# A change to a kernel

A Trainium2 kernel in raw Bass. Each change is traced through the code before it is run; then its result is given, and at the end why.

## The inputs

From the reference program:

~~~python
kernel_name = 'mk_adj_preln_d4_adj_r2_f6c5da'
~~~

The reference program's inputs, by name, type and shape:

~~~text
x: float32 [8, 1024, 128]
adj: int32 [8, 1024, 1024]
L0_gnn_W: float32 [256, 128]
L0_gnn_b: float32 [128]
L1_gnn_W: float32 [128, 128]
L1_gnn_a: float32 [256, 1]
L2_gnn_W: float32 [128, 128]
L2_gnn_a: float32 [1, 256]
L3_gnn_w_rel1: float32 [2, 128, 128]
L3_gnn_w_root1: float32 [128, 128]
L3_gnn_b1: float32 [128]
L3_gnn_w_rel2: float32 [2, 128, 128]
L3_gnn_w_root2: float32 [128, 128]
L3_gnn_b2: float32 [128]
~~~

## The kernel

This version passes the check below. Lines that stand in the diff are not repeated here, as marked.

~~~python
from contextlib import ExitStack
import concourse.bass as bass
from concourse import mybir
ALU = mybir.AluOpType
ACT = mybir.ActivationFunctionType
AX_X = mybir.AxisListType.X
F32 = mybir.dt.float32
F16 = mybir.dt.float16
BF16 = mybir.dt.bfloat16
I32 = mybir.dt.int32
U32 = mybir.dt.uint32
P = 128
EPS = 1e-5
# ... lines 14 to 19 stand in the diff
              L3_gnn_w_rel1, L3_gnn_w_root1, L3_gnn_b1, L3_gnn_w_rel2, L3_gnn_w_root2, L3_gnn_b2, out):
    B, N, C = x.shape
    T = N // P
    ROUNDS = -(-SAMPLES // 8)
    assert C == P and T == 8
    with ExitStack() as ctx:
        def sb(name, shape, dt):
            return ctx.enter_context(nc.sbuf_tensor(name, shape, dt))
        def sem(name):
            return ctx.enter_context(nc.semaphore(name))
        h0_rows = [nc.dram_tensor(f"h0_rows{q}", [N + 1, C], F32, kind="Internal").ap() for q in range(2)]
        ident = sb("ident", [P, P], F32)
        ident_bf = sb("ident_bf", [P, P], BF16)
        ones = sb("ones", [P, P], F32)
        ones_bf = sb("ones_bf", [P, P], BF16)
        zero_row = sb("zero_row", [1, C], F32)
        countdown = sb("countdown", [P, N], F16)
        w0 = sb("w0", [P, 2, C], F32)
        b0_row = sb("b0_row", [1, HALF], F32)
        w1 = sb("w1", [P, C], F32)
        w2 = sb("w2", [P, C], F32)
        w1T = sb("w1T", [P, C], F32)
        w2T = sb("w2T", [P, C], F32)
        att_cols = sb("att_cols", [P, 4], F32)
        att_wide = sb("att_wide", [P, 4, P], F32)
        score_w = sb("score_w", [P, 4, P], F32)
        conv_w = sb("conv_w", [P, 4, C], F32)
        conv_b = sb("conv_b", [P, 2], F32)
# ... lines 48 to 59 stand in the diff
        hT = sb("hT", [P, N], F32)
        aggT = sb("aggT", [P, N], F32)
        gn = sb("gn", [P, T, C], F32)
        rowneg = sb("rowneg", [P, N], F32)
        rowneg02 = sb("rowneg02", [P, N], F32)
        colneg = sb("colneg", [P, T], F32)
        tmp = sb("tmp", [P, N], F32)
        score = sb("score", [P, 2, N], F32)
        prob = sb("prob", [P, 2, N], F32)
        probT = sb("probT", [P, 2, N], F32)
        negmax = sb("negmax", [P, T], F32)
# ... lines 71 to 77 stand in the diff
        ebuf = prob[:, 1, :]
        hcT = sb("hcT", [P, N], F32)
# ... lines 80 to 86 stand in the diff
        consts_ready = sem("consts_ready")
        weights_in = sem("weights_in")
        wT_ps = sem("wT_ps")
        wT_sb = sem("wT_sb")
        att_wide_ready = sem("att_wide_ready")
        score_w_ps = sem("score_w_ps")
        score_w_sb = sem("score_w_sb")
        zero_stored = sem("zero_stored")
# ... lines 95 to 106 stand in the diff
        hT_sb = sem("hT_sb")
        aggT_sb = sem("aggT_sb")
        lin0_ps = sem("lin0_ps")
        mask_ready = sem("mask_ready")
        maskT_ps = sem("maskT_ps")
        maskT_sb = sem("maskT_sb")
        hn_ready = sem("hn_ready")
        hnT_ps = sem("hnT_ps")
        proj_ps = sem("proj_ps")
        proj_sb = sem("proj_sb")
        score_ready = sem("score_ready")
        prob_sb = sem("prob_sb")
        gz_ready = sem("gz_ready")
# ... lines 120 to 130 stand in the diff
        conv_ps = sem("conv_ps")
        hc_ready = sem("hc_ready")
        hc_ps = sem("hc_ps")
        x_final = sem("x_final")
        out_stored = sem("out_stored")
        dve_step = sem("dve_step")
        x_v = x.rearrange("b (t p) c -> b p t c", p=P)
        out_v = out.rearrange("b (t p) c -> b p t c", p=P)
        adj_v = adj.rearrange("b (t p) j -> b t p j", p=P)
        WEIGHT_DMAS = 16
# ... lines 141 to 160 stand in the diff
                (att_cols[:, 0:1], L1_gnn_a[0:C]), (att_cols[:, 1:2], L1_gnn_a[C:2 * C]),
                (att_cols[:, 2:3], L2_gnn_a[:, C:2 * C].rearrange("a o -> o a")),
                (att_cols[:, 3:4], L2_gnn_a[:, 0:C].rearrange("a o -> o a")),
                (conv_w[:, 0, :], L3_gnn_w_root1), (conv_w[:, 1, :], L3_gnn_w_rel1[1]),
                (conv_w[:, 2, :], L3_gnn_w_root2), (conv_w[:, 3, :], L3_gnn_w_rel2[1]),
                (conv_b[:, 0:1], L3_gnn_b1.rearrange("(o a) -> o a", a=1)),
                (conv_b[:, 1:2], L3_gnn_b2.rearrange("(o a) -> o a", a=1)),
            ):
# ... lines 169 to 200 stand in the diff
            iteration(B - 2, 0, ahead=1)
            iteration(B - 1, 1, ahead=0)
            sp.wait_ge(out_stored, 16 * B)
        @block.gpsimd
        def _(pool):
            nc.gpsimd.memset(zero_row[:, :], 0.0)
            nc.gpsimd.memset(ones[:, :], 1.0)
            nc.gpsimd.memset(ones_bf[:, :], 1.0)
            nc.gpsimd.iota(countdown[:, :], pattern=[[-1, N]], base=N, channel_multiplier=0,
                           allow_small_or_imprecise_dtypes=True)
            nc.gpsimd.memset(ident[:, :], 0.0).then_inc(consts_ready, 1)
            pool.wait_ge(consts_ready, 1)
            nc.gpsimd.affine_select(out=ident[:, :], in_=ident[:, :], compare_op=ALU.not_equal, fill=1.0, base=0,
                                    pattern=[[-1, P]], channel_multiplier=1).then_inc(consts_ready, 1)
            pool.wait_ge(consts_ready, 2)
            nc.gpsimd.tensor_copy(ident_bf[:, :], ident[:, :]).then_inc(consts_ready, 1)
            pool.wait_ge(zero_stored, 32)
            def gather(g, q, first=False):
# ... lines 219 to 232 stand in the diff
                gather(pair * 2 + 2, 0)
# ... lines 234 to 244 stand in the diff
                act.wait_ge(proj_ps, 2 * g + 1 + layer)
                nc.scalar.mul(colneg[:, :], psD[:, 0:T], SLOPE - 1.0)
                nc.scalar.mul(rowneg[:, :], psC[:, :], -1.0)
                nc.scalar.mul(rowneg02[:, :], psC[:, :], -SLOPE)
                nc.scalar.copy(gn[:, :, :].rearrange("p t c -> p (t c)"), psA[:, :]).then_inc(proj_sb, 1)
            def softmax(g, layer, t):
                n = 8 * layer + t
                act.wait_ge(score_ready, 16 * g + n + 1)
                if layer == 0 and t >= 2:
                    act.wait_ge(pv_done, 8 * g + t - 1)
                if layer == 1 and t >= 2:
                    act.wait_ge(probT_ps, 8 * g + t - 1)
                nc.scalar.activation(prob[:, t % 2, :], score[:, t % 2, :], ACT.Exp, bias=negmax[:, t:t + 1],
                                     scale=-1.0, accum_out=total[:, t:t + 1]).then_inc(prob_sb, 1)
            def move_probT(g, t):
                act.wait_ge(probT_ps, 8 * g + t + 1)
# ... lines 261 to 299 stand in the diff
            def link(ins):
                chain["n"] += 1
                ins.then_inc(dve_step, 1)
                dve.wait_ge(dve_step, chain["n"])
            def restart_links():
                dve.sem_clear(dve_step)
                chain["n"] = 0
# ... lines 307 to 313 stand in the diff
                for t in range(T):
# ... lines 315 to 336 stand in the diff
                    if r == 0:
# ... lines 338 to 353 stand in the diff
                    dve.wait_ge(prob_sb, 16 * g + n - 1)
                leaky = (tmp, hcT)[t % 2][:, :]
                link(V.scalar_tensor_tensor(out=leaky, in0=rowneg[:, :], scalar=colneg[:, t:t + 1],
                                            in1=rowneg02[:, :], op0=ALU.add, op1=ALU.min))
                V.tensor_tensor_reduce(out=score[:, t % 2, :], in0=leaky, in1=(maskT, mask)[layer][:, t, :],
                                       scale=1.0, scalar=3e38, op0=ALU.add, op1=ALU.min,
                                       accum_out=negmax[:, t:t + 1]).then_inc(score_ready, 1)
            def scale_rows(g, t):
                dve.wait_ge(prob_sb, 16 * g + t + 1)
                link(V.reciprocal(rtotal[:, t:t + 1], total[:, t:t + 1]))
# ... lines 364 to 424 stand in the diff
                for t in range(T):
# ... lines 426 to 471 stand in the diff
            iteration(B - 2, 0, ahead=1)
            iteration(B - 1, 1, ahead=0)
        @block.tensor
        def _(pe):
            def transposes(dst, src, identity):
                for t in range(T):
                    last = nc.tensor.transpose(dst[:, t * P:(t + 1) * P], src[:, t * P:(t + 1) * P], identity)
                return last
            def flat(a):
                return a.rearrange("p t c -> p (t c)")
            pe.wait_ge(weights_in, 16 * 18)
            pe.wait_ge(consts_ready, 3)
            nc.tensor.transpose(psA[:, 0:P], w1[:, :], ident[:, :])
            nc.tensor.transpose(psA[:, P:2 * P], w2[:, :], ident[:, :]).then_inc(wT_ps, 1)
            pe.wait_ge(wT_sb, 1)
            pe.wait_ge(att_wide_ready, 1)
            nc.tensor.matmul(psB[:, 0:2 * P], w1T[:, :], flat(att_wide[:, 0:2, :]), start=True, stop=True)
            nc.tensor.matmul(psB[:, 2 * P:4 * P], w2[:, :], flat(att_wide[:, 2:4, :]), start=True, stop=True).then_inc(score_w_ps, 1)
            pe.wait_ge(score_w_sb, 1)
            def project(g, layer):
                weight = (w1, w2T)[layer]
                pe.wait_ge(hn_ready, 3 * g + 1 + layer)
                transposes(psB, flat(hn[:, :, :]), ident[:, :]).then_inc(hnT_ps, 1)
                pe.wait_ge(hT_sb, 5 * g + (2, 4)[layer])
                for t in range(T):
                    nc.tensor.matmul(psD[:, t:t + 1], hT[:, t * P:(t + 1) * P], score_w[:, 2 * layer + 1, 0:1], start=True, stop=True)
                for h in range(N // HALF):
                    nc.tensor.matmul(psC[:, h * HALF:(h + 1) * HALF], score_w[:, 2 * layer, :], hT[:, h * HALF:(h + 1) * HALF],
                                     start=True, stop=True)
                for t in range(T):
# ... lines 502 to 508 stand in the diff
                            last = nc.tensor.matmul(psA[:, h * HALF:(h + 1) * HALF], parts[:, k, t * P:(t + 1) * P],
                                                    mask[:, t, h * HALF:(h + 1) * HALF],
                                                    start=(k == 0 and t == 0), stop=(k == 2 and t == T - 1))
                last.then_inc(neigh_ps, 1)
                rootT = (hT, hcT)[n]
                pe.wait_ge(neighT_sb, 2 * g + n + 1)
                if n == 0:
                    pe.wait_ge(hT_sb, 5 * g + 5)
                for h in range(N // HALF):
                    cols = slice(h * HALF, (h + 1) * HALF)
                    nc.tensor.matmul(psD[:, cols], conv_w[:, 2 * n, :], rootT[:, cols], start=True, stop=False)
                    last = nc.tensor.matmul(psD[:, cols], conv_w[:, 2 * n + 1, :], aggT[:, cols], start=False, stop=True)
                last.then_inc(conv_ps, 1)
                pe.wait_ge(hc_ready, 2 * g + n + 1)
                transposes(psB, hcT, ident[:, :]).then_inc(hc_ps, 1)
            def attend(g, t):
                pe.wait_ge(probT_sb, 8 * g + t + 1)
                for j in range(T):
                    last = nc.tensor.matmul(psA[:, t * P:(t + 1) * P], probT[:, t % 2, j * P:(j + 1) * P], gn[:, j, :],
                                            start=(j == 0), stop=(j == T - 1))
                last.then_inc(ctx_done, 1)
            def iteration(g, q):
# ... lines 531 to 537 stand in the diff
                    nc.tensor.matmul(psA[:, h * HALF:(h + 1) * HALF], ones[0:1, :], b0_row[0:1, :], start=True, stop=False,
                                     skip_group_check=True)
                    for t in range(h * T // 2, (h + 1) * T // 2):
                        rows = slice(t * P, (t + 1) * P)
                        nc.tensor.matmul(psA[:, rows], hT[:, rows], w0[:, 0, :], start=False, stop=False, skip_group_check=True)
                        last = nc.tensor.matmul(psA[:, rows], aggT[:, rows], w0[:, 1, :], start=False, stop=True, skip_group_check=True)
                last.then_inc(lin0_ps, 1)
                pe.wait_ge(mask_ready, 3 * g + 1)
                for t in range(T):
                    if t >= 2:
                        pe.wait_ge(maskT_sb, 8 * g + t - 1)
                    for j in range(T):
                        last = nc.tensor.transpose(psDb[:, t % 2, j], mask[:, t, j * P:(j + 1) * P], ident_bf[:, :])
                    last.then_inc(maskT_ps, 1)
                pe.wait_ge(maskT_sb, 8 * g + T)
                project(g, 0)
                for t in range(T):
                    pe.wait_ge(prob_sb, 16 * g + t + 1)
                    pe.wait_ge(gz_ready, 8 * g + t + 1)
                    for h in range(N // HALF):
                        cols = slice(h * HALF, (h + 1) * HALF)
                        last = nc.tensor.matmul(psB[:, cols], gz[:, t % 2, :], prob[:, t % 2, cols], start=(t == 0), stop=(t == T - 1))
                    last.then_inc(pv_done, 1)
                pe.wait_ge(hT_sb, 5 * g + 3)
                transposes(psC, hT, ident[:, :]).then_inc(att1_ps, 1)
                project(g, 1)
                pe.wait_ge(proj_sb, 2 * g + 2)
                for t in range(T):
                    pe.wait_ge(prob_sb, 16 * g + 8 + t + 1)
                    if t >= 2:
                        pe.wait_ge(probT_sb, 8 * g + t - 1)
                    transposes((psB, psC)[t % 2], prob[:, t % 2, :], ident[:, :]).then_inc(probT_ps, 1)
                    if t >= 1:
                        attend(g, t - 1)
                attend(g, T - 1)
                pe.wait_ge(hn_ready, 3 * g + 3)
                transposes(psB, flat(hn[:, :, :]), ident[:, :]).then_inc(hnT_ps, 1)
                pe.wait_ge(mask_ready, 3 * g + 3)
                for h in range(N // HALF):
                    for t in range(T):
                        last = nc.tensor.matmul(psC[:, h * HALF:(h + 1) * HALF], ones_bf[:, :], mask[:, t, h * HALF:(h + 1) * HALF],
                                                start=(t == 0), stop=(t == T - 1))
                last.then_inc(deg_ps, 1)
                conv(g, 0)
                conv(g, 1)
            with pe.Fori(0, (B - 2) // 2) as pair:
                for q in range(2):
                    iteration(pair * 2 + q, q)
            iteration(B - 2, 0)
            iteration(B - 1, 1)
_INS = ['x', 'adj', 'L0_gnn_W', 'L0_gnn_b', 'L1_gnn_W', 'L1_gnn_a', 'L2_gnn_W', 'L2_gnn_a', 'L3_gnn_w_rel1',
        'L3_gnn_w_root1', 'L3_gnn_b1', 'L3_gnn_w_rel2', 'L3_gnn_w_root2', 'L3_gnn_b2']
_OUTS = [((8, 1024, 128), 'float32')]
def kernel(**inputs):
    import numpy as _np
    import concourse.bacc as _bacc
    from concourse import mybir as _mybir
    from concourse.bass_utils import run_bass_kernel_spmd as _run
    nc = _bacc.Bacc("TRN2", target_bir_lowering=False, num_devices=1)
    arrays, args = {}, []
    for name in _INS:
        a = _np.ascontiguousarray(inputs[name])
        arrays[f"in_{name}_dram"] = a
        args.append(nc.dram_tensor(f"in_{name}_dram", a.shape, _mybir.dt.from_np(a.dtype), kind="ExternalInput").ap())
    for i, (shape, dtype) in enumerate(_OUTS):
        dt = _mybir.dt.from_np(_np.dtype(dtype))
        args.append(nc.dram_tensor(f"out_{i}_dram", shape, dt, kind="ExternalOutput").ap())
    gnn_stack(nc, *args)
    r = _run(nc, [arrays], core_ids=[0])
    return r.results[0]["out_0_dram"]
~~~

## The check

Each version is built for the chip and then run in the instruction-level simulator with its race detector on. The run must end, and the outputs must be finite and agree with the reference within bounds. A version can fail by a data race, a semaphore race, a deadlock, NaN or inf, wrong values, a read of memory that it has not written, or a refusal by the build. The simulator fills memory that was never written with NaN and refuses most reads of bytes that still belong to an earlier tile.

## Change 1, to the kernel above

~~~diff
--- before.py
+++ after.py
@@ -14,6 +14,7 @@
 SLOPE = 0.2
 BIG = 9e15
 SAMPLES = 25
+GSLOTS = 3
 HALF = 512
 ROOT_SEED = 1597463007.0
 def gnn_stack(nc, x, adj, L0_gnn_W, L0_gnn_b, L1_gnn_W, L1_gnn_a, L2_gnn_W, L2_gnn_a,
@@ -48,12 +49,12 @@
         xs = [sb(f"xs{q}", [P, T, C], F32) for q in range(2)]
         kinds = [sb(f"kinds{q}", [P, T, N], BF16) for q in range(2)]
         h0 = [sb(f"h0_{q}", [P, T, C], F32) for q in range(2)]
-        agg = [sb(f"agg{q}", [P, T, C], F32) for q in range(2)]
-        raw = sb("raw", [P, 3, N], I32)
+        agg = sb("agg", [P, T, C], F32)
+        raw = sb("raw", [P, 2, N], I32)
         key = sb("key", [P, N], F16)
         top = sb("top", [P, 8 * ROUNDS], F16)
-        idx = sb("idx", [P, 4, 8 * ROUNDS], U32)
-        gath = sb("gath", [P, 2, SAMPLES * C], F32)
+        idx = sb("idx", [P, T, 8 * ROUNDS], U32)
+        gath = sb("gath", [P, GSLOTS, SAMPLES * C], F32)
         mask = sb("mask", [P, T, N], BF16)
         maskT = sb("maskT", [P, T, N], BF16)
         hn = sb("hn", [P, T, C], F32)
@@ -71,7 +72,7 @@
         total = sb("total", [P, T], F32)
         rtotal = sb("rtotal", [P, T], F32)
         gz = sb("gz", [P, 2, C], F32)
-        parts = sb("parts", [P, 3, N], BF16)
+        parts = score[:, :, :].bitcast(BF16).rearrange("p a n -> p (a n)")[:, 0:3 * N].rearrange("p (a n) -> p a n", a=3)
         ideg = probT[:, 0, :]
         pos = probT[:, 1, :]
         rest = prob[:, 0, :]
@@ -80,7 +81,9 @@
         stats = sb("stats", [P, T, 6], F32)
         mv = sb("mv", [P, T, 2], F32)
         var = sb("var", [P, T], F32)
-        root = sb("root", [P, T], F32)
+        root = sb("root", [P, 2, T], F32)
+        shift = sb("shift", [P, 2, T], F32)
+        conv_negb = sb("conv_negb", [P, 2], F32)
         sq = sb("sq", [P, T], F32)
         psA, psB, psC, psD = [ctx.enter_context(nc.psum_tensor(n, [P, N], F32)) for n in ("psA", "psB", "psC", "psD")]
         psDb = psD[:, :].bitcast(BF16).rearrange("p (h t i) -> p h t i", h=2, t=T)
@@ -95,12 +98,16 @@
         sp_turn = sem("sp_turn")
         pool_turn = sem("pool_turn")
         x_in = sem("x_in")
-        adj_in = [sem(f"adj_in{i}") for i in range(3)]
+        adj_in = [sem(f"adj_in{i}") for i in range(2)]
         raw_used = sem("raw_used")
+        kinds_sb = sem("kinds_sb")
+        x0_in = sem("x0_in")
+        norm0_ready = sem("norm0_ready")
+        norm_ready = sem("norm_ready")
         h0_ready = sem("h0_ready")
         h0_stored = sem("h0_stored")
         idx_ready = sem("idx_ready")
-        gathered = [sem(f"gathered{i}") for i in range(2)]
+        gathered = [sem(f"gathered{i}") for i in range(GSLOTS)]
         reduced = sem("reduced")
         h0T_ps = sem("h0T_ps")
         aggT_ps = sem("aggT_ps")
@@ -120,11 +127,12 @@
         pv_done = sem("pv_done")
         att1_ps = sem("att1_ps")
         elu_arg = sem("elu_arg")
-        elu_exp = sem("elu_exp")
+        elu_sb = sem("elu_sb")
         probT_ps = sem("probT_ps")
         probT_sb = sem("probT_sb")
         ctx_done = sem("ctx_done")
-        parts_ready = sem("parts_ready")
+        part_sb = sem("part_sb")
+        rest_ready = sem("rest_ready")
         deg_ps = sem("deg_ps")
         neigh_ps = sem("neigh_ps")
         neighT_sb = sem("neighT_sb")
@@ -141,20 +149,29 @@
         block = ctx.enter_context(nc.Block())
         @block.sync
         def _(sp):
+            def load_x0(g, q):
+                sp.dma_start(h0[q][:, :, :], x_v[g]).then_inc(x0_in, 16)
             def load_x(g, q):
                 sp.dma_start(xs[q][:, :, :], x_v[g]).then_inc(x_in, 16)
             def store_h0(g, q):
                 sp.wait_ge(h0_ready, g + 1)
                 sp.sem_inc(sp_turn, 1)
                 sp.dma_start(h0_rows[q][0:N].rearrange("(t p) c -> p t c", p=P), h0[q][:, :, :]).then_inc(h0_stored, 16)
-            def adj_tile(g, t, first=False):
+            def load_adj(g, t, first=False):
                 if not first:
-                    sp.wait_ge(raw_used, 8 * g + (-1, 0, -2, 1, 2, 3, 4, 5)[t])
+                    sp.wait_ge(raw_used, 8 * g + t - 1)
                     sp.sem_inc(sp_turn, 1)
-                sp.dma_start(raw[:, t % 3, :], adj_v[g, t]).then_inc(adj_in[t % 3], 16)
-            load_x(0, 0)
-            for t in range(3):
-                adj_tile(0, t, first=True)
+                    sp.wait_ge(kinds_sb, 8 * g + t - 1)
+                    sp.sem_inc(sp_turn, 1)
+                sp.dma_start(raw[:, t % 2, :], adj_v[g, t]).then_inc(adj_in[t % 2], 16)
+            load_x0(0, 0)
+            load_adj(0, 0, first=True)
+            load_adj(0, 1, first=True)
+            sp.wait_ge(consts_ready, 1)
+            for q in range(2):
+                sp.dma_start(h0_rows[q][N:N + 1, :], zero_row[0:1, :]).then_inc(zero_stored, 16)
+            store_h0(0, 0)
+            load_adj(0, 2)
             for dst, src in (
                 (w0[:, 0, :], L0_gnn_W[0:C]), (w0[:, 1, :], L0_gnn_W[C:2 * C]),
                 (w1[:, :], L1_gnn_W), (w2[:, :], L2_gnn_W),
@@ -169,32 +186,37 @@
                 sp.dma_start(dst, src).then_inc(weights_in, 16)
             for r in range(HALF // C):
                 sp.dma_start(b0_row[0:1, r * C:(r + 1) * C], L0_gnn_b.rearrange("(a o) -> a o", a=1)).then_inc(weights_in, 16)
-            sp.wait_ge(consts_ready, 1)
-            for q in range(2):
-                sp.dma_start(h0_rows[q][N:N + 1, :], zero_row[0:1, :]).then_inc(zero_stored, 16)
-            store_h0(0, 0)
+            load_x(0, 0)
             for t in range(3, T):
-                adj_tile(0, t)
+                load_adj(0, t)
+            load_x0(1, 1)
+            load_adj(1, 0)
+            store_h0(1, 1)
+            load_adj(1, 1)
+            load_adj(1, 2)
             load_x(1, 1)
-            adj_tile(1, 0)
-            adj_tile(1, 1)
-            store_h0(1, 1)
             def iteration(g, q, ahead=2):
-                if ahead >= 1:
-                    for t in range(2, T):
-                        adj_tile(g + 1, t)
+                if ahead >= 2:
+                    sp.wait_ge(h0T_ps, g + 1)
+                    sp.sem_inc(sp_turn, 1)
+                    load_x0(g + 2, q)
+                if ahead >= 1:
+                    for t in range(3, T):
+                        load_adj(g + 1, t)
+                if ahead >= 2:
+                    load_adj(g + 2, 0)
+                    sp.wait_ge(reduced, 8 * g + 8)
+                    sp.sem_inc(sp_turn, 1)
+                    store_h0(g + 2, q)
+                    load_adj(g + 2, 1)
                 sp.wait_ge(x_final, g + 1)
                 sp.sem_inc(sp_turn, 1)
                 sp.dma_start(out_v[g], xs[q][:, :, :]).then_inc(out_stored, 16)
                 if ahead >= 2:
+                    load_adj(g + 2, 2)
                     sp.wait_ge(out_stored, 16 * g + 16)
                     sp.sem_inc(sp_turn, 1)
                     load_x(g + 2, q)
-                    adj_tile(g + 2, 0)
-                    adj_tile(g + 2, 1)
-                    sp.wait_ge(reduced, 8 * g + 8)
-                    sp.sem_inc(sp_turn, 1)
-                    store_h0(g + 2, q)
             with sp.Fori(0, (B - 2) // 2) as pair:
                 for q in range(2):
                     iteration(pair * 2 + q, q)
@@ -219,14 +241,14 @@
                 pool.wait_ge(h0_stored, 16 * g + 16)
                 for t in range(T):
                     pool.wait_ge(idx_ready, 8 * g + t + 1)
-                    if not (first and t < 2):
-                        pool.wait_ge(reduced, 8 * g + t - 1)
+                    if not (first and t < GSLOTS):
+                        pool.wait_ge(reduced, 8 * g + (-1, 0, -2, 1, 2, 3, 4, 5)[t])
                     pool.sem_inc(pool_turn, 1)
                     for s in range(SAMPLES):
                         nc.gpsimd.indirect_dma_start(
-                            out=gath[:, t % 2, s * C:(s + 1) * C], out_offset=None, in_=h0_rows[q][:, :],
-                            in_offset=bass.IndirectOffsetOnAxis(ap=idx[:, t % 4, s:s + 1], axis=0),
-                        ).then_inc(gathered[t % 2], 16)
+                            out=gath[:, t % GSLOTS, s * C:(s + 1) * C], out_offset=None, in_=h0_rows[q][:, :],
+                            in_offset=bass.IndirectOffsetOnAxis(ap=idx[:, t, s:s + 1], axis=0),
+                        ).then_inc(gathered[t % GSLOTS], 16)
             gather(0, 0, first=True)
             with pool.Fori(0, (B - 2) // 2) as pair:
                 gather(pair * 2 + 1, 1)
@@ -234,11 +256,6 @@
             gather(B - 1, 1)
         @block.scalar
         def _(act):
-            act.wait_ge(wT_ps, 1)
-            nc.scalar.copy(w1T[:, :], psA[:, 0:P])
-            nc.scalar.copy(w2T[:, :], psA[:, P:2 * P]).then_inc(wT_sb, 1)
-            act.wait_ge(score_w_ps, 1)
-            nc.scalar.copy(score_w[:, :, :].rearrange("p a c -> p (a c)"), psB[:, 0:HALF]).then_inc(score_w_sb, 1)
             def projections(g, layer):
                 act.wait_ge(hnT_ps, 3 * g + 1 + layer)
                 nc.scalar.activation(hT[:, :], psB[:, :], ACT.Relu).then_inc(hT_sb, 1)
@@ -261,39 +278,102 @@
                 if t >= 2:
                     act.wait_ge(ctx_done, 8 * g + t - 1)
                 nc.scalar.copy(probT[:, t % 2, :], (psB, psC)[t % 2][:, :]).then_inc(probT_sb, 1)
+            def copy_kinds(g, q, t):
+                act.wait_ge(adj_in[t % 2], 16 * (4 * g + t // 2 + 1))
+                nc.scalar.copy(kinds[q][:, t, :], raw[:, t % 2, :]).then_inc(kinds_sb, 1)
+            def normalise(src, dst, which, func):
+                for t in range(T):
+                    last = nc.scalar.activation(dst[:, t, :], src[:, t, :], func, bias=shift[:, which, t:t + 1],
+                                                scale=root[:, which, t:t + 1])
+                return last
+            def normalise0(g, q):
+                act.wait_ge(norm0_ready, g + 1)
+                normalise(h0[q], h0[q], 1, ACT.Relu).then_inc(h0_ready, 1)
+            def normalise_x(g, q, layer):
+                act.wait_ge(norm_ready, 3 * g + layer)
+                normalise(xs[q], hn, 0, ACT.Relu if layer == 3 else ACT.Identity).then_inc(hn_ready, 1)
             def elu(g, n):
+                src = psC if n == 0 else psD
+                act.wait_ge(att1_ps if n == 0 else conv_ps, g + 1 if n == 0 else 2 * g + n)
+                nc.scalar.activation(ebuf, src[:, :], ACT.Relu, scale=-1.0,
+                                     bias=0.0 if n == 0 else conv_negb[:, n - 1:n]).then_inc(elu_arg, 1)
+                if n > 0:
+                    nc.scalar.activation(pos, src[:, :], ACT.Relu, bias=conv_b[:, n - 1:n])
                 act.wait_ge(elu_arg, 3 * g + n + 1)
-                nc.scalar.activation(ebuf, tmp[:, :], ACT.Exp).then_inc(elu_exp, 1)
-            def iteration(g, q):
+                nc.scalar.activation(ebuf, ebuf, ACT.Exp, scale=-1.0).then_inc(elu_sb, 1)
+            def split(g, n, src):
+                nc.scalar.copy(parts[:, 0, :], src).then_inc(part_sb, 1)
+                for k in range(1, 3):
+                    act.wait_ge(rest_ready, 4 * g + 2 * n + k)
+                    nc.scalar.copy(parts[:, k, :], (rest, tmp[:, :])[k - 1]).then_inc(part_sb, 1)
+            def iteration(g, q, ahead=2):
+                o = 1 - q
                 act.wait_ge(h0T_ps, g + 1)
                 nc.scalar.copy(hT[:, :], psB[:, :]).then_inc(hT_sb, 1)
                 act.wait_ge(aggT_ps, g + 1)
                 nc.scalar.copy(aggT[:, :], psC[:, :]).then_inc(aggT_sb, 1)
+                if ahead >= 1:
+                    copy_kinds(g + 1, o, 3)
                 for t in range(T):
                     act.wait_ge(maskT_ps, 8 * g + t + 1)
                     nc.scalar.copy(maskT[:, :, t * P:(t + 1) * P], psDb[:, t % 2]).then_inc(maskT_sb, 1)
+                normalise_x(g, q, 1)
+                if ahead >= 1:
+                    copy_kinds(g + 1, o, 4)
                 projections(g, 0)
                 for t in range(T):
                     softmax(g, 0, t)
+                if ahead >= 1:
+                    copy_kinds(g + 1, o, 5)
                 act.wait_ge(pv_done, 8 * g + T)
                 nc.scalar.copy(hT[:, :], psB[:, :]).then_inc(hT_sb, 1)
                 elu(g, 0)
-                act.wait_ge(gz_ready, 8 * g + T)
+                normalise_x(g, q, 2)
+                if ahead >= 1:
+                    copy_kinds(g + 1, o, 6)
                 projections(g, 1)
                 for t in range(T):
                     softmax(g, 1, t)
                     if t >= 1:
                         move_probT(g, t - 1)
                 move_probT(g, T - 1)
+                if ahead >= 1:
+                    copy_kinds(g + 1, o, 7)
+                normalise_x(g, q, 3)
+                act.wait_ge(hn_ready, 3 * g + 3)
+                split(g, 0, hn[:, :, :].rearrange("p t c -> p (t c)"))
                 act.wait_ge(hnT_ps, 3 * g + 3)
                 nc.scalar.copy(hT[:, :], psB[:, :]).then_inc(hT_sb, 1)
+                if ahead >= 2:
+                    normalise0(g + 2, q)
+                    act.wait_ge(mask_ready, 3 * g + 3)
+                    copy_kinds(g + 2, q, 0)
                 elu(g, 1)
+                act.wait_ge(hc_ps, 2 * g + 1)
+                split(g, 1, psB[:, :])
+                if ahead >= 2:
+                    copy_kinds(g + 2, q, 1)
                 elu(g, 2)
+                if ahead >= 2:
+                    copy_kinds(g + 2, q, 2)
+            copy_kinds(0, 0, 0)
+            normalise0(0, 0)
+            for t in range(1, T):
+                copy_kinds(0, 0, t)
+            act.wait_ge(wT_ps, 1)
+            nc.scalar.copy(w1T[:, :], psA[:, 0:P])
+            nc.scalar.copy(w2T[:, :], psA[:, P:2 * P]).then_inc(wT_sb, 1)
+            act.wait_ge(score_w_ps, 1)
+            nc.scalar.copy(score_w[:, :, :].rearrange("p a c -> p (a c)"), psB[:, 0:HALF]).then_inc(score_w_sb, 1)
+            nc.scalar.mul(conv_negb[:, :], conv_b[:, :], -1.0)
+            normalise0(1, 1)
+            for t in range(3):
+                copy_kinds(1, 1, t)
             with act.Fori(0, (B - 2) // 2) as pair:
                 for q in range(2):
                     iteration(pair * 2 + q, q)
-            iteration(B - 2, 0)
-            iteration(B - 1, 1)
+            iteration(B - 2, 0, ahead=1)
+            iteration(B - 1, 1, ahead=0)
         @block.vector
         def _(dve):
             chain = {"n": 0}
@@ -307,7 +387,8 @@
             V = nc.vector
             def flat(a):
                 return a.rearrange("p t c -> p (t c)")
-            def normalise(src, dst, relu):
+            def moments(src, which):
+                y, m = root[:, which, :], shift[:, which, :]
                 for t in range(T):
                     last = V.bn_stats(stats[:, t, :], src[:, t, :])
                 link(last)
@@ -315,22 +396,16 @@
                     last = V.bn_aggr(mv[:, t, :], stats[:, t, :])
                 link(last)
                 link(V.tensor_scalar(var[:, :], mv[:, :, 1], EPS, None, ALU.add))
-                link(V.tensor_scalar(root[:, :].bitcast(I32), var[:, :].bitcast(I32), -0.5, ROOT_SEED, ALU.mult, ALU.add))
+                link(V.tensor_scalar(y.bitcast(I32), var[:, :].bitcast(I32), -0.5, ROOT_SEED, ALU.mult, ALU.add))
                 for _ in range(3):
-                    link(V.tensor_tensor(sq[:, :], root[:, :], root[:, :], ALU.mult))
+                    link(V.tensor_tensor(sq[:, :], y, y, ALU.mult))
                     link(V.tensor_tensor(sq[:, :], sq[:, :], var[:, :], ALU.mult))
                     link(V.tensor_scalar(sq[:, :], sq[:, :], -0.5, 1.5, ALU.mult, ALU.add))
-                    link(V.tensor_tensor(root[:, :], root[:, :], sq[:, :], ALU.mult))
-                for t in range(T):
-                    last = V.tensor_scalar(dst[:, t, :], src[:, t, :], mv[:, t, 0:1], root[:, t:t + 1], ALU.subtract, ALU.mult)
-                if relu:
-                    link(last)
-                    last = V.tensor_scalar(flat(dst[:, :, :]), flat(dst[:, :, :]), 0.0, None, ALU.max)
-                return last
-            def select(g, q, t):
-                dve.wait_ge(adj_in[t % 3], 16 * ((3 if t % 3 < 2 else 2) * g + t // 3 + 1))
-                V.tensor_scalar(kinds[q][:, t, :], raw[:, t % 3, :], -1.0, 2.0, ALU.max, ALU.min)
-                link(V.scalar_tensor_tensor(out=key[:, :], in0=raw[:, t % 3, :], scalar=0.0, in1=countdown[:, :],
+                    link(V.tensor_tensor(y, y, sq[:, :], ALU.mult))
+                return V.scalar_tensor_tensor(out=m, in0=mv[:, :, 0], scalar=-1.0, in1=y, op0=ALU.mult, op1=ALU.mult)
+            def select(g, t):
+                dve.wait_ge(adj_in[t % 2], 16 * (4 * g + t // 2 + 1))
+                link(V.scalar_tensor_tensor(out=key[:, :], in0=raw[:, t % 2, :], scalar=0.0, in1=countdown[:, :],
                                             op0=ALU.not_equal, op1=ALU.mult))
                 for r in range(ROUNDS):
                     link(V.max(top[:, 8 * r:8 * r + 8], key[:, :]))
@@ -338,16 +413,15 @@
                         dve.sem_inc(raw_used, 1)
                     if r < ROUNDS - 1:
                         link(V.match_replace(key[:, :], top[:, 8 * r:8 * r + 8], key[:, :], 0.0))
-                V.tensor_scalar(idx[:, t % 4, :], top[:, :], -1.0, float(N), ALU.mult, ALU.add).then_inc(idx_ready, 1)
-            def reduce(g, q, t):
-                dve.wait_ge(gathered[t % 2], 16 * SAMPLES * (4 * g + t // 2 + 1))
-                V.tensor_reduce(out=agg[q][:, t, :], in_=gath[:, t % 2, :].rearrange("p (s c) -> p c s", c=C),
+                V.tensor_scalar(idx[:, t, :], top[:, :], -1.0, float(N), ALU.mult, ALU.add).then_inc(idx_ready, 1)
+            def reduce(g, t):
+                slot = t % GSLOTS
+                dve.wait_ge(gathered[slot], 16 * SAMPLES * ((3, 3, 2)[slot] * g + t // GSLOTS + 1))
+                V.tensor_reduce(out=agg[:, t, :], in_=gath[:, slot, :].rearrange("p (s c) -> p c s", c=C),
                                 axis=AX_X, op=ALU.max).then_inc(reduced, 1)
             def head(g, q):
-                dve.wait_ge(x_in, 16 * g + 16)
-                normalise(xs[q], h0[q], True).then_inc(h0_ready, 1)
-                select(g, q, 0)
-                select(g, q, 1)
+                dve.wait_ge(x0_in, 16 * g + 16)
+                moments(h0[q], 1).then_inc(norm0_ready, 1)
             def scores(g, layer, t):
                 n = 8 * layer + t
                 if n >= 2:
@@ -364,61 +438,56 @@
                 if t >= 2:
                     dve.wait_ge(pv_done, 8 * g + t - 1)
                 V.tensor_scalar(gz[:, t % 2, :], gn[:, t, :], rtotal[:, t:t + 1], None, ALU.mult).then_inc(gz_ready, 1)
-            def split(src):
-                link(V.tensor_copy(parts[:, 0, :], src))
-                link(V.tensor_tensor(rest, src, parts[:, 0, :], ALU.subtract))
-                link(V.tensor_copy(parts[:, 1, :], rest))
-                link(V.tensor_tensor(rest, rest, parts[:, 1, :], ALU.subtract))
-                V.tensor_copy(parts[:, 2, :], rest).then_inc(parts_ready, 1)
+            def split(g, n, src):
+                dve.wait_ge(part_sb, 6 * g + 3 * n + 1)
+                V.tensor_tensor(rest, src, parts[:, 0, :], ALU.subtract).then_inc(rest_ready, 1)
+                dve.wait_ge(part_sb, 6 * g + 3 * n + 2)
+                V.tensor_tensor(tmp[:, :], rest, parts[:, 1, :], ALU.subtract).then_inc(rest_ready, 1)
             def conv(g, n):
                 dve.wait_ge(neigh_ps, 2 * g + n + 1)
                 V.tensor_tensor(aggT[:, :], psA[:, :], ideg, ALU.mult).then_inc(neighT_sb, 1)
-                dve.wait_ge(conv_ps, 2 * g + n + 1)
-                V.tensor_scalar(tmp[:, :], psD[:, :], conv_b[:, n:n + 1], 0.0, ALU.add, ALU.min).then_inc(elu_arg, 1)
-                link(V.tensor_scalar(pos, psD[:, :], conv_b[:, n:n + 1], 0.0, ALU.add, ALU.max))
-                dve.wait_ge(elu_exp, 3 * g + n + 2)
+                dve.wait_ge(elu_sb, 3 * g + n + 2)
                 V.scalar_tensor_tensor(out=hcT[:, :], in0=ebuf, scalar=-1.0, in1=pos,
                                        op0=ALU.add, op1=ALU.add).then_inc(hc_ready, 1)
             def iteration(g, q, ahead=2):
-                o = 1 - q
+                X = flat(xs[q][:, :, :])
                 restart_links()
-                X = flat(xs[q][:, :, :])
-                if ahead >= 1:
-                    select(g + 1, o, 2)
                 V.tensor_scalar(flat(mask[:, :, :]), flat(kinds[q][:, :, :]), 0.0, BIG, ALU.is_le, ALU.mult).then_inc(mask_ready, 1)
+                if ahead >= 1:
+                    select(g + 1, 3)
+                dve.wait_ge(x_in, 16 * g + 16)
                 dve.wait_ge(lin0_ps, g + 1)
                 link(V.scalar_tensor_tensor(out=X, in0=psA[:, :], scalar=0.0, in1=X, op0=ALU.max, op1=ALU.add))
-                normalise(xs[q], hn, False).then_inc(hn_ready, 1)
-                if ahead >= 1:
-                    reduce(g + 1, o, 0)
-                    select(g + 1, o, 3)
+                moments(xs[q], 0).then_inc(norm_ready, 1)
+                if ahead >= 1:
+                    select(g + 1, 4)
+                    reduce(g + 1, 0)
                 dve.wait_ge(maskT_sb, 8 * g + T)
                 dve.wait_ge(proj_sb, 2 * g + 1)
                 for t in range(T):
                     scores(g, 0, t)
                     if t >= 1:
                         scale_rows(g, t - 1)
-                    if t == T // 2 and ahead >= 1:
-                        select(g + 1, o, 4)
                 scale_rows(g, T - 1)
                 if ahead >= 1:
-                    reduce(g + 1, o, 1)
-                dve.wait_ge(att1_ps, g + 1)
-                V.tensor_scalar(tmp[:, :], psC[:, :], 0.0, None, ALU.min).then_inc(elu_arg, 1)
+                    reduce(g + 1, 1)
+                    select(g + 1, 5)
+                dve.wait_ge(elu_arg, 3 * g + 1)
                 link(V.scalar_tensor_tensor(out=X, in0=psC[:, :], scalar=0.0, in1=X, op0=ALU.max, op1=ALU.add))
-                dve.wait_ge(elu_exp, 3 * g + 1)
+                dve.wait_ge(elu_sb, 3 * g + 1)
                 link(V.scalar_tensor_tensor(out=X, in0=ebuf, scalar=-1.0, in1=X, op0=ALU.add, op1=ALU.add))
-                normalise(xs[q], hn, False).then_inc(hn_ready, 1)
+                moments(xs[q], 0).then_inc(norm_ready, 1)
                 V.tensor_scalar(flat(mask[:, :, :]), flat(kinds[q][:, :, :]), 0.0, BIG, ALU.is_equal, ALU.mult).then_inc(mask_ready, 1)
                 if ahead >= 1:
-                    select(g + 1, o, 5)
+                    select(g + 1, 6)
+                    reduce(g + 1, 2)
                 dve.wait_ge(mask_ready, 3 * g + 2)
                 dve.wait_ge(proj_sb, 2 * g + 2)
                 for t in range(T):
                     scores(g, 1, t)
-                    if t == T // 2 and ahead >= 1:
-                        reduce(g + 1, o, 2)
-                        select(g + 1, o, 6)
+                if ahead >= 1:
+                    select(g + 1, 7)
+                    reduce(g + 1, 3)
                 dve.wait_ge(prob_sb, 16 * g + 16)
                 link(V.reciprocal(rtotal[:, :], total[:, :]))
                 dve.wait_ge(ctx_done, 8 * g + T)
@@ -426,46 +495,53 @@
                     last = V.scalar_tensor_tensor(out=xs[q][:, t, :], in0=psA[:, t * P:(t + 1) * P],
                                                   scalar=rtotal[:, t:t + 1], in1=xs[q][:, t, :], op0=ALU.mult, op1=ALU.add)
                 link(last)
-                normalise(xs[q], hn, True).then_inc(hn_ready, 1)
+                moments(xs[q], 0).then_inc(norm_ready, 1)
                 V.tensor_scalar(flat(mask[:, :, :]), flat(kinds[q][:, :, :]), 1.0, None, ALU.is_equal).then_inc(mask_ready, 1)
-                dve.wait_ge(hn_ready, 3 * g + 3)
-                split(flat(hn[:, :, :]))
-                if ahead >= 1:
-                    reduce(g + 1, o, 3)
-                    select(g + 1, o, 7)
+                split(g, 0, flat(hn[:, :, :]))
+                if ahead >= 2:
+                    head(g + 2, q)
                 dve.wait_ge(deg_ps, g + 1)
                 link(V.tensor_scalar(ideg, psC[:, :], 1.0, None, ALU.max))
                 link(V.reciprocal(ideg, ideg))
+                if ahead >= 1:
+                    reduce(g + 1, 4)
+                if ahead >= 2:
+                    select(g + 2, 0)
                 conv(g, 0)
                 dve.wait_ge(hc_ps, 2 * g + 1)
-                split(psB[:, :])
-                if ahead >= 1:
-                    reduce(g + 1, o, 4)
+                split(g, 1, psB[:, :])
+                if ahead >= 1:
+                    reduce(g + 1, 5)
+                if ahead >= 2:
+                    select(g + 2, 1)
                 conv(g, 1)
                 dve.wait_ge(hc_ps, 2 * g + 2)
                 V.tensor_tensor(X, psB[:, :], X, ALU.add).then_inc(x_final, 1)
                 if ahead >= 1:
-                    reduce(g + 1, o, 5)
-                if ahead >= 2:
-                    head(g + 2, q)
-                if ahead >= 1:
-                    reduce(g + 1, o, 6)
-                    reduce(g + 1, o, 7)
+                    reduce(g + 1, 6)
+                if ahead >= 2:
+                    select(g + 2, 2)
+                if ahead >= 1:
+                    reduce(g + 1, 7)
             dve.wait_ge(consts_ready, 3)
             head(0, 0)
+            select(0, 0)
+            select(0, 1)
             dve.wait_ge(weights_in, 16 * 18)
             for a in range(4):
                 last = V.tensor_scalar(att_wide[:, a, :], ones[:, :], att_cols[:, a:a + 1], None, ALU.mult)
             last.then_inc(att_wide_ready, 1)
-            select(0, 0, 2)
-            select(0, 0, 3)
-            for t in range(6):
-                reduce(0, 0, t)
-                if t < 4:
-                    select(0, 0, t + 4)
+            for t in range(2, T):
+                select(0, t)
+                if t >= 3:
+                    reduce(0, t - 3)
             head(1, 1)
-            reduce(0, 0, 6)
-            reduce(0, 0, 7)
+            select(1, 0)
+            reduce(0, 5)
+            select(1, 1)
+            reduce(0, 6)
+            select(1, 2)
+            reduce(0, 7)
             with dve.Fori(0, (B - 2) // 2) as pair:
                 for q in range(2):
                     iteration(pair * 2 + q, q)
@@ -502,7 +578,7 @@
                     last = nc.tensor.matmul(psA[:, t * P:(t + 1) * P], hT[:, t * P:(t + 1) * P], weight[:, :], start=True, stop=True)
                 last.then_inc(proj_ps, 1)
             def conv(g, n):
-                pe.wait_ge(parts_ready, 2 * g + n + 1)
+                pe.wait_ge(part_sb, 6 * g + 3 * n + 3)
                 for h in range(N // HALF):
                     for k in range(3):
                         for t in range(T):
@@ -531,7 +607,7 @@
                 pe.wait_ge(h0_ready, g + 1)
                 pe.wait_ge(reduced, 8 * g + T)
                 transposes(psB, flat(h0[q][:, :, :]), ident[:, :]).then_inc(h0T_ps, 1)
-                transposes(psC, flat(agg[q][:, :, :]), ident[:, :]).then_inc(aggT_ps, 1)
+                transposes(psC, flat(agg[:, :, :]), ident[:, :]).then_inc(aggT_ps, 1)
                 pe.wait_ge(hT_sb, 5 * g + 1)
                 pe.wait_ge(aggT_sb, g + 1)
                 for h in range(N // HALF):
~~~

### Trace

1. Hunks in order.
- GSLOTS=3. `agg` goes from two buffers to one, `raw` from 3 slots to 2, `idx` from 4 to 8, `gath` from 2 to 3.
- `parts` becomes a bf16 view of `score`; `root`, `shift` and `conv_negb` are reshaped or new.
- New semaphores: `kinds_sb`, `x0_in`, `norm0_ready`, `norm_ready`, `elu_sb`, `part_sb`, `rest_ready`.
- SP: `load_x0` into h0, a later `load_x`, a new adjacency schedule.
- Pool: three gather slots.
- ACT: takes over kinds, the normalise apply, elu and the split casts.
- DVE: keeps moments, select and reduce.
- PE: waits on `part_sb`, reads the single `agg`.

2. Space per partition. `gath` grows 12800 B and `idx` 512 B. `agg`, `raw` and `parts` free 4096 + 4096 + 6144 = 14336 B. Small tensors add about 100 B, so the total falls. The view of `score` takes 6144 of 8192 B.

3. `raw` slots. Tile t waits `raw_used` and `kinds_sb` at 8g+t-1, which is the count after tile t-2. For (1,0) that is 7, tile (0,6), same slot 0. `adj_in` waits 16*(4g+t//2+1), four tiles per slot per g. Both readers are done before the next DMA is issued, so only one increment source is in flight. Correct.

4. Gather slots. Slot 0 serves t=0,3,6, slot 1 t=1,4,7, slot 2 t=2,5, giving (3,3,2). Reuse waits: t=0 needs the old t=6, 8g-1; t=1 needs t=7, 8g; t=2 needs t=5, 8g-2; t=3 needs 8g+1. All match the tuple.

5. `agg` single: could `reduce(g+1, 0)` overwrite before the transposes read? It follows `dve.wait_ge(lin0_ps, g + 1)`, and PE increments that after the transposes. Ordered.

6. kinds without a direct DVE wait. In iteration 0 the mask reads kinds[0]. DVE ran `select(1, 1)`, whose adj DMA waited `kinds_sb` 8, the count of tile (0,7). Later iterations pass through `elu_sb` or `part_sb`. The write `copy_kinds(g + 2, q, 0)` follows `mask_ready` 3g+3. Dropping the clamp changes no comparison with 0 or 1, since a nonzero integer does not round to either in bf16 except 1 itself.

7. `parts` over `score`. ACT writes after its own last softmax read, and DVE writes `score` again only after `neigh_ps` 2g+2. PE's reads for n=0 end before `hc_ps` 2g+1, which ACT awaits before split 1. `rest_ready` counts 4 per g and `part_sb` 6 per g; PE waits 6g+3n+3. `rest` and `tmp` are read by ACT before their next write, by the `part_sb` waits.

8. elu. `ebuf` = relu(-x-b), then exp of its negative, `pos` = relu(x+b): correct. For n=0, DVE reads psC only after `elu_arg`, when ACT has finished with psC. For n>0, only ACT reads psD; PE rewrites psD after `part_sb` 6g+6, or after `hT_sb` of g+1. `pos` and `ebuf` are rewritten after `hc_ps` 2g+1, hence after DVE's read. The activation takes [128,1] pointers for scale and bias, which the ScalarE page of the Trainium skill allows.

9. normalise. `norm_ready` 3g+1..3g+3 matches three `moments(xs...)` per g. The rewrite of root[:,0] follows `proj_sb`, `prob_sb` and later waits, all after ACT's read. The removed `gz_ready` wait protected `gn`; `norm_ready` 3g+2 now follows DVE's gz operations.

10. Deadlock. ACT at `copy_kinds(g+2,q,1)` needs the DMA after `store_h0(g+2,q)`, which needs `normalise0(g+2)`, earlier on ACT. `copy_kinds(g+2,q,2)` needs a load after `x_final`, which needs `elu(g,2)`, earlier on ACT. No cycle appears.

11. h0 DMAs. `load_x0(g+2)` follows `h0T_ps` g+1, which implies that DVE passed `head(g+1)`, so x0_in's wait is already met when the next DMA is issued. For `h0_stored`, store(1) comes after load_adj(1,0) with `raw_used` 7, select(0,6), which sits behind reduce(0,2), hence behind Pool's wait for 16. For g+2, `raw_used` 8g+15 is behind reduce(g+1,1). One DMA per wait there.

12. `x_in`. Formerly `head` waited `x_in` 16g+16, and that preceded the next load. Now the wait stands in `iteration`: `dve.wait_ge(x_in, 16 * g + 16)`. SP issues `load_x(0, 0)`, then adj tiles, `load_x0(1,1)`, tile (1,0), `store_h0(1,1)`, tiles (1,1) and (1,2), then `load_x(1, 1)`. Does any wait on that path imply that x(0) has landed? `raw_used` 9 and `kinds_sb` 9 come from select(1,0) and ACT's copy; `h0_ready` 2 comes from `normalise0(1,1)`. DVE's prologue waits x0_in, consts, weights, adj_in, gathered; ACT's prologue never waits `x_in`. None of them is on `x_in`.

13. So no wait on `x_in` stands before x(1) is issued on the same semaphore, while DVE waits only for 16. Each DMA adds 16 in parts from up to 16 engines. The DMA page of the Trainium skill says completion is not FIFO per issuing engine, and that two DMAs in flight on one semaphore can satisfy an intermediate wait before the first has landed. With both in flight, DVE could read xs0 before x(0) completes.

14. Middle trip, g=2. x(2) is issued at the end of SP's iteration 0 and x(3) at the end of iteration 1, after `out_stored` 32. DVE's wait for x(2), value 48, is in iteration 2. The last wait before x(3), `out_stored` 32, concerns iteration 1, whose DVE wait is `x_in` 32. Again no wait on `x_in` 48 stands before x(3) is issued. Last trip g=7: the wait is 128, the total, and is safe.

15. Could the time gap hide an overlap? In plain timing x(0) lands long before x(1) starts, so values would be right; a check on ordering does not count the gap. The remaining semaphores keep one DMA in flight or wait for the whole total.

16. Weighing. Buffers, counts, PSUM turns and slots close. The open place is `x_in`, where the wait is intermediate at every trip but the last. A gap there would leave the xs read unordered too, but it would be met as the semaphore fault at the first such wait. The forecast is a semaphore race; the remaining doubt is whether the checker treats DMAs of one queue as ordered.

Verdict before the run: it fails with a semaphore race (chance of passing: 24 in 100).

### Result

The version passed the check.

## Why change 1 passed

A near version failed with a data race:

~~~text
PsumBankConflict: PSUM bank conflict (core 0): DVE READ(psC) and the earlier Activation READ(psC) both use PSUM bank 4, partitions 0-31, and nothing orders them: the earlier instruction is Activation instruction #67 and engine DVE is only synchronized with Activation instructions through #66.
Prior Instruction I-3171 : ACT Activation wait:S[att1_ps]>=R[Activation_tmp_3048] out=[dt.float32@prob_set+1024:[[2048, 128], [1, 1024]]] in=[dt.float32@psC_set:[[1024, 128], [1, 1024]], 0, -1, 0] func=ActivationFunctionType.Relu  update:S[elu_arg]++1
[cut]
~~~

From that version to this one:

~~~diff
--- before.py
+++ after.py
@@ -473,5 +473,5 @@
                     reduce(g + 1, 1)
                     select(g + 1, 5)
-                dve.wait_ge(att1_ps, g + 1)
+                dve.wait_ge(elu_arg, 3 * g + 1)
                 link(V.scalar_tensor_tensor(out=X, in0=psC[:, :], scalar=0.0, in1=X, op0=ALU.max, op1=ALU.add))
                 dve.wait_ge(elu_sb, 3 * g + 1)
~~~

The easiest place to break is the first elu, where both ScalarE and VectorE read `psC` after PE raises `att1_ps`. ScalarE does `nc.scalar.activation(ebuf, src[:, :], ACT.Relu, scale=-1.0, ...).then_inc(elu_arg, 1)` with `src` = `psC`. VectorE then folds `psC` into `X`. Two reads of one bank still need an order.

`dve.wait_ge(elu_arg, 3 * g + 1)` gives it. ScalarE increments `elu_arg` three times per g, so 3g+1 is the completion of the n = 0 Relu, its only read of `psC` there.

The near version waited on `att1_ps`, which orders both engines after PE but not against each other. Its message names this pair: DVE READ(psC) against the Activation READ(psC) that updates `elu_arg`, bank 4, with DVE synchronized only through Activation #66 while the reader is #67.

The rule comes from the message and from the Trainium skill's PSUM page, which counts ScalarE-read with VectorE-read on one bank and quadrant as a collision on trn2.

The intermediate `x_in` waits in the trace are present in this passing version. The checker accepts them, likely because adjacency tiles issued after each x load on the same queue are waited for before the next x load. The DMA page says that an engine's increment lands only after every earlier write from that SDMA engine; a chip was not run.

The trace in hindsight. The forecast was wrong. Steps 12 to 16 turned an incomplete reading of the code into a checker failure. No printed wait on `x_in` stands before `load_x(1, 1)`, and wait values 16 through 112 can each have a later x load in flight; but `raw_used` 9 and `kinds_sb` 9 follow the landing of tile (1,0), which SP issued after x(0) on the same queue. What was left unchecked was whether the waits on the adjacency tiles, issued after x(0) on the same queue, imply that x(0) has landed. Step 16 named the order of DMAs of one queue as a doubt and still gave it little weight. The SP program shows that all x loads share one queue and one semaphore, and that adjacency tiles are loaded and waited for between them. The DMA page has an engine's increment land only after its earlier writes, so neither the reading of the code nor the forecast of a reported race stands.

Step 8 did reach the decisive place: "DVE reads psC only after `elu_arg`". Step 16 named no PSUM access as the risky one. Recounting the space sum, the raw and gather slots, and the `elu_arg` and `part_sb` counts finds no other false step.

To carry over. When work on one PSUM bank is split between ScalarE and VectorE, check that the second reader waits on the first reader's completion, not only on the PE producer. Keep a DMA-order hazard taken from a skill page apart from a forecast of what the checker reports for DMAs on one queue.
